# A change to a kernel

A Trainium2 kernel in Tile for eight cores. Each change is traced through the code before it is run; then its result is given, and at the end why.

## The inputs

From the reference program:

~~~python
kernel_name = 'mk_decoder_postln_d1_seqx_r4_eae3f8'
~~~

The reference program's inputs, by name, type and shape, before any split over the cores:

~~~text
x: bfloat16 [64, 128, 256]
ctx_768: bfloat16 [64, 128, 192]
L0_attn_time_decay: bfloat16 [256]
L0_attn_time_first: bfloat16 [256]
L0_attn_Wk: bfloat16 [256, 256]
L0_attn_Wv: bfloat16 [256, 256]
L0_attn_Wr: bfloat16 [256, 256]
L0_attn_Wo: bfloat16 [256, 256]
L0_attn_ln_gamma: bfloat16 [256]
L0_attn_ln_beta: bfloat16 [256]
L0_xattn_Wq: bfloat16 [256, 512]
L0_xattn_Wk: bfloat16 [192, 512]
L0_xattn_Wv: bfloat16 [192, 512]
L0_xattn_Wout: bfloat16 [512, 256]
L0_xattn_bout: bfloat16 [256]
L0_ffn_group_centroids: bfloat16 [8, 256]
L0_ffn_expert_centroids: bfloat16 [32, 256]
L0_ffn_bias: bfloat16 [32]
L0_ffn_wg: bfloat16 [32, 256, 512]
L0_ffn_wu: bfloat16 [32, 256, 512]
L0_ffn_wd: bfloat16 [32, 512, 256]
L0_ffn_sg: bfloat16 [256, 512]
L0_ffn_su: bfloat16 [256, 512]
L0_ffn_sd: bfloat16 [512, 256]
~~~

## The kernel

This version passes the check below. Parts that the changes do not touch are left out, as marked.

~~~python
import numpy as np
import concourse.bass as bass
import concourse.tile as tile
from concourse import mybir
from concourse.masks import make_identity
from concourse.libnrt import ArmIdentity, get_dma_mask_from_physical
F32 = mybir.dt.float32
BF = mybir.dt.bfloat16
I32 = mybir.dt.int32
U32 = mybir.dt.uint32
ALU = mybir.AluOpType
ACT = mybir.ActivationFunctionType
AX = mybir.AxisListType
NT = 8
D = 256
E = 32
CAP = 1280
LCAP = 1024
MAIN = 256
ROW = 132
OOB = 1 << 20
NP, NP3 = 5, 4
RELOAD = (1, 2, 4, 5, 7, 8, 1)
ENG = mybir.EngineType
def input_shard_spec():
    return {}
def kernel(tc, ins, outs):
# ... lines 28 to 30 left out
    xbuf = nc.dram_tensor("xbuf_rows", [E * LCAP, ROW], F32)
    ybuf = nc.dram_tensor("ybuf_rows", [NT * 128 * 4, D], BF)
    with tc.sbuf_pool(name="const", bufs=1) as cp, \
# ... lines 34 to 42 left out
        wgd = ins["L0_ffn_wg"].rearrange("e (kb p) h -> p e kb h", p=128)
        wud = ins["L0_ffn_wu"].rearrange("e (kb p) h -> p e kb h", p=128)
        wdd = ins["L0_ffn_wd"].rearrange("e (kb p) h -> p e kb h", p=128)
        wslots = []
        def weight_slot(pool):
            k = len(wslots)
            wslots.append([pool.tile([128, 2, 2, 512], BF, name="wg%d" % k), pool.tile([128, 2, 2, 512], BF, name="wu%d" % k),
                           pool.tile([128, 2, 4, D], BF, name="wd%d" % k)])
        def load_pair(k, j):
            for t, w in zip(wslots[k], (wgd, wud, wdd)):
                nc.sync.dma_start(out=t[:], in_=w[:, 2 * j:2 * j + 2])
            return wslots[k]
        wpairs = []
        with tc.sbuf_pool(name='pha1', bufs=1, side="right") as ap, tc.sbuf_pool(name='pha2', bufs=3, side="right") as sp:
            a1_cm = tc.sbuf_pool(name='pha3', bufs=1)
            a1 = a1_cm.__enter__()
            x_sb = a1.tile([128, NT, D], BF, name="x_sb")
# ... lines 60 to 62 left out
            vraw = a1.tile([8, 128], BF, name="vraw")
# ... lines 64 to 66 left out
            for n in ("Wk", "Wv", "Wr", "Wo"):
                watt[n] = a1.tile([128, 2, D], BF, name="raw" + n)
                nc.scalar.dma_start(out=watt[n][:], in_=ins["L0_attn_" + n].rearrange("(db p) c -> p db c", p=128))
            ctx_sb = a1.tile([128, NT, 192], BF, name="ctx_sb")
            cv = ins["ctx_768"].rearrange("(i c) t d -> c t i d", c=8)
            nc.sync.dma_start(out=ctx_sb[:], in_=cv[bass.ds(pid_sp, 1)])
            wq = a1.tile([128, 2, 512], BF, name="wq")
            nc.sync.dma_start(out=wq[:], in_=ins["L0_xattn_Wq"].rearrange("(kb p) h -> p kb h", p=128))
            wkx = a1.tile([128, 2, 512], BF, name="wkx")
            wvx = a1.tile([128, 2, 512], BF, name="wvx")
# ... lines 77 to 79 left out
            wout = ap.tile([128, 4, D], BF, name="wout")
            nc.sync.dma_start(out=wout[:], in_=ins["L0_xattn_Wout"].rearrange("(kb p) h -> p kb h", p=128))
            bout = ap.tile([1, D], BF, name="bout")
            nc.sync.dma_start(out=bout[:], in_=ins["L0_xattn_bout"].rearrange("(o d) -> o d", o=1))
            cen = a1.tile([40, D], BF, name="cen")
            nc.sync.dma_start(out=cen[0:8, :], in_=ins["L0_ffn_group_centroids"][:, :])
            nc.sync.dma_start(out=cen[8:40, :], in_=ins["L0_ffn_expert_centroids"][:, :])
            ebias_b = ap.tile([128, E], BF, name="ebias_b")
            nc.sync.dma_start(out=ebias_b[:], in_=ins["L0_ffn_bias"].rearrange("(o d) -> o d", o=1).to_broadcast([128, E]))
            sg = cp.tile([128, 2, 512], BF, name="sg")
            su = cp.tile([128, 2, 512], BF, name="su")
            sd = cp.tile([128, 4, D], BF, name="sd")
# ... lines 92 to 94 left out
            nhalf = cp.tile([128, 8], F32, name="nhalf")
            nc.vector.memset(nhalf[:], -0.5)
            identb = cp.tile([128, 128], BF, name="identb")
            make_identity(nc, identb[:])
            identf = ap.tile([128, 128], F32, name="identf")
            make_identity(nc, identf[:])
            ut = ap.tile([128, 128], BF, name="ut")
            nc.gpsimd.memset(ut[:], 1.0)
            nc.gpsimd.affine_select(out=ut[:], in_=ut[:], compare_op=ALU.is_gt, fill=0.0, base=0,
                                    pattern=[[1, 128]], channel_multiplier=-1)
            ones128 = ap.tile([128, 128], BF, name="ones128")
            nc.vector.memset(ones128[:], 1.0)
            ebase = ap.tile([1, E], BF, name="ebase")
            nc.gpsimd.iota(ebase[:], pattern=[[LCAP, E]], base=0, channel_multiplier=0, allow_small_or_imprecise_dtypes=True)
            eidx = ap.tile([128, E], F32, name="eidx")
            nc.gpsimd.iota(eidx[:], pattern=[[1, E]], base=0, channel_multiplier=0, allow_small_or_imprecise_dtypes=True)
            dest = ap.tile([128, NT, 4], F32, name="dest")
            nc.gpsimd.iota(dest[:], pattern=[[512, NT], [1, 4]], base=0, channel_multiplier=4, allow_small_or_imprecise_dtypes=True)
            rowid = ap.tile([128, 8], F32, name="rowid")
            nc.gpsimd.iota(rowid[:], pattern=[[128, 8]], base=0, channel_multiplier=1, allow_small_or_imprecise_dtypes=True)
            zrow = a1.tile([128, 264], F32, name="zrow")
            nc.vector.memset(zrow[:], 0.0)
            ebias = ap.tile([128, E], F32, name="ebias")
            nc.gpsimd.tensor_copy(ebias[:], ebias_b[:])
            vps = psG.tile([128, 8], BF, name="gg")
            nc.tensor.transpose(vps[:], vraw[:], identb[0:8, 0:8])
            vf = a1.tile([128, 8], F32, name="vf")
            nc.scalar.copy(vf[:], vps[:])
            gamf, betf = vf[:, 4:6], vf[:, 6:8]
            sgv = a1.tile([128, 4], F32, name="sgv")
            nc.scalar.activation(sgv[:], vf[:, 0:4], ACT.Tanh, scale=0.5)
            tdf, tfh = sgv[:, 0:2], sgv[:, 2:4]
            nc.vector.tensor_scalar(tdf, tdf, 0.5, 0.5, ALU.mult, ALU.add)
            nc.vector.tensor_scalar(tfh, tfh, 0.25, 0.25, ALU.mult, ALU.add)
            epsv = cp.tile([128, 2], F32, name="epsv")
            nc.vector.memset(epsv[:, 0:1], 1e-5)
            nc.vector.memset(epsv[:, 1:2], 1e-37)
            selh = ap.tile([128, 4, 128], BF, name="selh")
            nc.vector.memset(selh[:], 0.0)
            for r in range(2):
                nc.gpsimd.affine_select(out=selh[64 * r:64 * r + 4], in_=selh[64 * r:64 * r + 4], compare_op=ALU.not_equal, fill=1.0, base=0,
                                        pattern=[[-1, 4], [0, 128]], channel_multiplier=1)
            nmxs = []
            for q in range(3):
                nmxs.append(ap.tile([128, 2, 64], BF, name="nmx%d" % q))
                nc.vector.memset(nmxs[q][:], 0.0)
            eye8 = a1.tile([32, 8, 8], F32, name="eye8")
            nc.gpsimd.memset(eye8[:], 0.0)
            nc.gpsimd.affine_select(out=eye8[:], in_=eye8[:], compare_op=ALU.not_equal, fill=1.0, base=0,
                                    pattern=[[1, 8], [-1, 8]], channel_multiplier=0)
            mine = ap.tile([32, 8], F32, name="mine")
            pid_v = nc.vector.partition_id()
            nc.vector.tensor_copy(mine[:], eye8[:, bass.ds(pid_v, 1), :].rearrange("p o c -> p (o c)"))
            one32 = ap.tile([32, 128], F32, name="one32")
            nc.vector.memset(one32[:], 1.0)
            zcol = a1.tile([128, 1], F32, name="zcol")
            nc.vector.memset(zcol[:], 0.0)
            Ed = a1.tile([128, 2, 128], F32, name="Ed")
            Fd = a1.tile([128, 2, 128], F32, name="Fd")
            for db in range(2):
                nc.vector.tensor_tensor_scan(Ed[:, db, :], tdf[:, db:db + 1].to_broadcast([128, 128]), zcol[:].to_broadcast([128, 128]), 0.5, ALU.mult, ALU.add)
                nc.vector.tensor_scalar(Fd[:, db, :], Ed[:, db, :], -1.0, tfh[:, db:db + 1], ALU.mult, ALU.add)
            reset = a1.tile([128, 4, 128], F32, name="reset")
            nc.vector.memset(reset[:], 1.0)
            nc.vector.memset(reset[:, :, 0:1], 0.0)
            yz = ybuf[:, :].rearrange("(q p r) d -> q p (r d)", p=128, r=8)
            xz = xbuf[:, :].rearrange("(e q p r) w -> q p e (r w)", e=E, p=128, q=LCAP // MAIN)
            for e in range(0, E, 4):
                nc.sync.dma_start(out=xz[0][:, e:e + 4], in_=zrow[:].unsqueeze(1).to_broadcast([128, 4, 264]))
            for q in range(4):
                nc.sync.dma_start(out=yz[q].rearrange("p (r d) -> p r d", r=4), in_=zrow[:, 0:256].bitcast(BF).unsqueeze(1).to_broadcast([128, 4, 512]))
            for j in range(NP):
                weight_slot(wp)
                wpairs.append(load_pair(j, j))
            wT = {}
            for n in ("Wk", "Wv", "Wr", "Wo"):
                wT[n] = a1.tile([128, 2, D], BF, name=n + "T")
                pt = psG.tile([128, 2, D], BF, name="gg")
# ... lines 173 to 176 left out
            cenf = a1.tile([40, D], F32, name="cenf")
            cjunk = a1.tile([40, D], BF, name="cjunk")
            css = a1.tile([40, 1], F32, name="css")
            nc.vector.tensor_copy(cenf[:], cen[:])
            nc.scalar.activation(cjunk[:], cenf[:], ACT.Square, accum_out=css[:])
            nc.vector.tensor_scalar(css[:], css[:], 1e-24, None, ALU.max)
            nc.gpsimd.tensor_tensor(css[:], css[:], nhalf[0:40, 0:1], ALU.pow)
            nc.vector.tensor_scalar(cenf[:], cenf[:], css[:], None, ALU.mult)
            cT = ap.tile([128, 2, 40], F32, name="cT")
            pc = psG.tile([128, 2, 40], F32, name="gg")
# ... lines 187 to 189 left out
            x1 = cp.tile([128, NT, D], F32, name="x1")
            x2 = cp.tile([128, NT, D], F32, name="x2")
            x2Tb = cp.tile([128, 2, NT * 128], BF, name="x2Tb")
            v_all = ap.tile([128, NT, 8, 65], BF, name="v_all")
            nc.gpsimd.memset(v_all[:, :, :, 64:65], 1.0)
            selacc = ap.tile([128, NT + 1, E], BF, name="selacc")
            nc.vector.memset(selacc[:, 0, :], 0.0)
            cnt_sb = ap.tile([128, NT], F32, name="cnt_sb")
            nc.vector.memset(cnt_sb[:], 0.0)
            scatters = []
            def ln_stats(src, n, tag):
                st = sp.tile([128, n, 6], F32, name=tag + "st")
                mv = sp.tile([128, n, 2], F32, name=tag + "mv")
                for j in range(n):
                    nc.vector.bn_stats(st[:, j, :], src[j])
                    nc.vector.bn_aggr(mv[:, j, :], st[:, j, :])
                rs = sp.tile([128, n], F32, name=tag + "rs")
                nc.vector.tensor_scalar(rs[:], mv[:, :, 1], 1e-5, None, ALU.add)
                nc.gpsimd.tensor_tensor(rs[:], rs[:], nhalf[:, 0:n], ALU.pow)
                return mv, rs
            def stage1(g):
                tl = (2 * g, 2 * g + 1)
                pool, tag = (psT, "tt") if g == 1 else (psG, "gg")
                xn = a1.tile([128, 2, D], BF, name="xn", bufs=2)
# ... lines 214 to 217 left out
                else:
                    nb1 = sp.tile([128, 2], F32, name="l1nb")
# ... lines 220 to 222 left out
                xnT = a1.tile([128, 2, 256], BF, name="xnT", bufs=2)
                pt = pool.tile([128, 2, 256], BF, name=tag)
# ... lines 225 to 229 left out
                for n in ("Wk", "Wv", "Wr"):
                    ps[n] = pool.tile([128, 2, 256], F32, name=tag)
# ... lines 232 to 234 left out
                    if n == "Wk":
                        ksb = a1.tile([128, 512], F32, name="ksb", bufs=2)
                        nc.scalar.copy(ksb[:], ps[n][:].rearrange("p a b -> p (a b)"))
                    if n == "Wv":
                        kv = a1.tile([128, 512], F32, name="kv", bufs=2)
                        nc.vector.tensor_tensor(kv[:], ksb[:], ps[n][:].rearrange("p a b -> p (a b)"), ALU.mult)
                th = a1.tile([128, 512], BF, name="th", bufs=2)
                nc.scalar.activation(th[:], ps["Wr"][:].rearrange("p a b -> p (a b)"), ACT.Tanh, scale=0.5)
                def seg(t):
                    return t[:].rearrange("p (a j b) -> p a j b", a=2, j=2)
                def rows2(t):
                    return t[:].unsqueeze(2).to_broadcast([128, 2, 2, 128])
                nc.vector.tensor_tensor(seg(ksb), seg(kv), rows2(Ed), ALU.mult)
                nc.gpsimd.tensor_tensor(seg(kv), seg(kv), rows2(Fd), ALU.mult)
                S = a1.tile([128, 512], F32, name="S", bufs=2)
# ... lines 250 to 252 left out
                oT = a1.tile([128, 2, 256], BF, name="oT", bufs=2)
                nc.vector.scalar_tensor_tensor(oT[:].rearrange("p a b -> p (a b)"), th[:], 1.0, S[:], ALU.add, ALU.mult)
                pa = pool.tile([128, 2, D], F32, name=tag)
# ... lines 256 to 260 left out
                nb = sp.tile([128, 2], F32, name="l2nb")
                nc.vector.scalar_tensor_tensor(nb[:], mv[:, :, 0], -1.0, rs[:], ALU.mult, ALU.mult)
                x1b = a1.tile([128, 2, D], BF, name="x1b", bufs=2)
# ... lines 264 to 266 left out
            def proj_kv(g):
                tl = (2 * g, 2 * g + 1)
                pool, tag = (psM, "sc") if g < 2 else (psG, "gg")
                cxT = a1.tile([128, 2, 256], BF, name="cxT", bufs=2)
                pt = pool.tile([128, 2, 256], BF, name=tag)
# ... lines 272 to 276 left out
                kT = sp.tile([128, 4, 256], BF, name="kT")
                for h2 in range(2):
                    pk = pool.tile([128, 2, 256], F32, name=tag)
# ... lines 280 to 284 left out
                for j, i in enumerate(tl):
                    js = slice(j * 128, (j + 1) * 128)
                    pv = pool.tile([128, 512], F32, name=tag)
# ... lines 288 to 291 left out
            def proj_q(g, x1b):
                pool, tag = (psT, "tt") if g == 1 else (psG, "gg")
                x1T = a1.tile([128, 2, 256], BF, name="x1T", bufs=2)
                pt = pool.tile([128, 2, 256], BF, name=tag)
# ... lines 296 to 299 left out
                qT = sp.tile([128, 4, 256], BF, name="qT")
                for h2 in range(2):
                    pq = pool.tile([128, 2, 256], F32, name=tag)
# ... lines 303 to 308 left out
            T = {}
            def maxima(i, kT, qT, rs1):
                js = slice((i % 2) * 128, (i % 2 + 1) * 128)
                tt = psT.tile([128, 512], F32, name="tt")
                T[i] = dict(js=js, kT=kT, qT=qT, rs1=rs1[:, i % 2:i % 2 + 1], tt=tt)
                nmx = nmxs[i % 3]
                ss = [psM.tile([128, 4, 128], F32, name="sc") for _ in range(2)]
# ... lines 316 to 323 left out
                nmT = sp.tile([128, 128], BF, name="nmT")
                nc.vector.tensor_copy(nmT[:], pm)
                T[i]["nmT"] = nmT
            def expo(i):
                t = T[i]
                js, kT, qT = t["js"], t["kT"], t["qT"]
                pT = sp.tile([128, 2, 4, 128], BF, name="pT", bufs=2)
                ss = [psM.tile([128, 4, 128], F32, name="sc") for _ in range(2)]
# ... lines 332 to 341 left out
            def values_ln(i):
                t = T[i]
                tt, pT = t["tt"], t["pT"]
                ob = sp.tile([128, 8, 64], BF, name="ob", bufs=2)
                rl = sp.tile([128, 8], F32, name="rl")
                po = psP.tile([128, 7, 65], F32, name="po")
# ... lines 348 to 357 left out
                aT = sp.tile([128, 4, 128], BF, name="aT", bufs=2)
                nc.scalar.copy(aT[:].rearrange("p a b -> p (a b)"), pt)
                pa = psP.tile([128, D], F32, name="po")
# ... lines 361 to 363 left out
                x2p = sp.tile([128, D], F32, name="x2p", bufs=2)
                nc.vector.scalar_tensor_tensor(x2p[:], x1[:, i, :], t["rs1"], pa[:], ALU.mult, ALU.add)
                st = sp.tile([128, 6], F32, name="l3st")
                mv = sp.tile([128, 2], F32, name="l3mv")
                nc.vector.bn_stats(st[:], x2p[:])
                nc.vector.bn_aggr(mv[:], st[:])
                vp = sp.tile([128, 2], F32, name="vp")
                nc.vector.tensor_tensor(vp[:], mv[:, 1:2].to_broadcast([128, 2]), epsv[:], ALU.add)
                rp = sp.tile([128, 2], F32, name="rp")
                nc.gpsimd.tensor_tensor(rp[:], vp[:], nhalf[:, 0:2], ALU.pow)
                nb = sp.tile([128, 1], F32, name="l3nb")
                nc.vector.scalar_tensor_tensor(nb[:], mv[:, 0:1], -1.0, rp[:, 0:1], ALU.mult, ALU.mult)
                nc.scalar.activation(x2[:, i, :], x2p[:], ACT.Identity, scale=rp[:, 0:1], bias=nb[:])
                rows = sp.tile([128, 4, ROW], F32, name="rows")
                rb = rows[:].rearrange("p k w -> p (k w)").bitcast(BF).rearrange("p (k w) -> p k w", k=4)
                nc.scalar.activation(rb[:, :, 0:D], x2p[:].unsqueeze(1).to_broadcast([128, 4, D]), ACT.Identity, scale=rp[:, 0:1], bias=nb[:])
                rinv = sp.tile([128, 1], F32, name="rinv")
# ... lines 381 to 385 left out
                xTf = sp.tile([128, 2, 128], F32, name="xTf", bufs=2)
# ... lines 387 to 392 left out
            def route(i):
# ... lines 394 to 396 left out
                g8 = sp.tile([128, 8], F32, name="g8")
                nc.vector.max(g8[:], gsc[:, 0:8])
                gpen = sp.tile([128, 8], F32, name="gpen")
                nc.vector.tensor_scalar(gpen[:], gsc[:, 0:8], g8[:, 3:4], -1e9, ALU.is_lt, ALU.mult)
                es = sp.tile([128, E], F32, name="es")
# ... lines 402 to 404 left out
                t8 = sp.tile([128, 8], F32, name="t8")
                nc.vector.max(t8[:], es[:])
                i8 = sp.tile([128, 8], U32, name="i8")
                nc.vector.max_index(i8[:], t8[:], es[:])
                nt0 = sp.tile([128, 1], F32, name="nt0")
                nc.vector.tensor_scalar(nt0[:], t8[:, 0:1], -1.0, None, ALU.mult)
                ge = sp.tile([128, 4], F32, name="ge")
                gs = sp.tile([128, 1], F32, name="gs")
                nc.scalar.activation(ge[:], t8[:, 0:4], ACT.Exp, bias=nt0[:], accum_out=gs[:])
                nc.vector.reciprocal(gs[:], gs[:])
                f8 = sp.tile([128, 4], F32, name="f8")
                nc.vector.tensor_copy(f8[:], i8[:, 0:4])
                oh = sp.tile([128, 4, E], F32, name="oh", bufs=2)
                nc.vector.tensor_tensor(oh[:], eidx[:].unsqueeze(1).to_broadcast([128, 4, E]),
                                        f8[:].unsqueeze(2).to_broadcast([128, 4, E]), ALU.is_equal)
                sel = sp.tile([128, E], BF, name="sel")
# ... lines 421 to 431 left out
                slf = sp.tile([128, 4], F32, name="slf")
                nc.vector.tensor_reduce(slf[:], oh[:], AX.X, ALU.add)
                sli = sp.tile([128, 4], I32, name="sli")
# ... lines 435 to 445 left out
            def shared_up(g, hb, hT, slots):
                pg, pu = [sl[:].rearrange("p a b -> p (a b)") if not isinstance(sl, tuple) else sl[0].tile([128, 512], F32, name=sl[1])[:] for sl in slots]
                for p_, w_ in ((pg, sg), (pu, su)):
                    for kb in range(2):
                        nc.tensor.matmul(p_, w_[:, kb, hb * 128:(hb + 1) * 128], x2Tb[:, kb, g * 512:(g + 1) * 512], start=kb == 0, stop=kb == 1)
                sl = shp.tile([128, 512], BF, name="silu", bufs=2)
                nc.scalar.activation(sl[:], pg, ACT.Tanh, scale=0.5)
                return lambda: shared_gate(hb, hT, sl, pg, pu)
            def shared_gate(hb, hT, sl, pg, pu):
                gu = shp.tile([128, 512], F32, name="gu")
                nc.vector.scalar_tensor_tensor(gu[:], sl[:], 1.0, pg, ALU.add, ALU.mult)
                nc.vector.tensor_tensor(hT[:, hb, :], gu[:], pu, ALU.mult)
            def shared_down(g, j, hT, slot):
                i = 4 * g + j
                py = slot[0].tile([128, D], F32, name=slot[1])
                for hb in range(4):
                    nc.tensor.matmul(py[:], hT[:, hb, j * 128:(j + 1) * 128], sd[:, hb, :], start=hb == 0, stop=hb == 3)
                nc.vector.scalar_tensor_tensor(xs[:, i, :], py[:], 0.5, x2[:, i, :], ALU.mult, ALU.add)
            GG, TT, SC, PO = (psG, "gg"), (psT, "tt"), (psM, "sc"), (psP, "po")
            def shared_ffn(g):
                hT = shp.tile([128, 4, 512], BF, name="shT")
                for hb in range(4):
                    shared_up(g, hb, hT, (GG, GG))()
                for j in range(4):
                    shared_down(g, j, hT, GG)
            xs = x1
            G = {}
            def group(g):
                x1b, rs = stage1(g)
                qT = proj_q(g, x1b)
                G[g] = (proj_kv(g), qT, rs)
            group(0)
            group(1)
            for i in range(-1, NT):
# ... lines 480 to 491 left out
                if i == 1:
# ... lines 493 to 497 left out
                    for j in range(NP, NP + NP3):
                        weight_slot(wp3)
                        wpairs.append(load_pair(j, j))
            shared_ffn(0)
            xrv = xbuf[:, :].rearrange("(e r) w -> e r w", e=E)
            def load_rows(b):
                xr = (shp if b in (0, 1, 5, 6) else sp).tile([128, 4, 2, ROW], F32, name="xr", bufs=2 if b in (0, 1, 5, 6) else 3)
                for c in range(2):
                    nc.sync.dma_start(out=xr[:, :, c, :], in_=xrv[4 * b:4 * b + 4, c * 128:c * 128 + 128, :].rearrange("e p w -> p e w"))
                return xr
            xrs = [load_rows(b) for b in range(2)]
            cnt_all = ap.tile([128, 8, NT], F32, name="cnt_all")
            with tc.collective(replica_groups=[list(range(8))], shared_outs=[cnt_all[:]], sems=1) as cc:
                (recv,) = cc.sems
                cc.remote_dma_broadcast_einops(cnt_all[:], cnt_sb[:], remote_sem=recv, repeat="R p f -> S p R f")
                cc.wait_inc(recv, 16, acquire=[cnt_all[:]])
            psG_cm.__exit__(None, None, None)
            psM_cm.__exit__(None, None, None)
            psP_cm.__exit__(None, None, None)
            psT_cm.__exit__(None, None, None)
            psT_cm = tc.psum_pool(name="psX", bufs=2)
            psT = psT_cm.__enter__()
# ... lines 520 to 525 left out
            pus = [psU.tile([128, 2, MAIN], F32, name="pu%d" % h2) for h2 in range(2)]
            ms_cm = tc.manual_schedule(engines={ENG.PE, ENG.DVE, ENG.Activation})
            ms_cm.__enter__()
            hT1 = shp.tile([128, 4, 512], BF, name="shT")
            GG, RT = (psG, "gg"), (psR, "rt")
            gates = [shared_up(1, 0, hT1, (GG, GG)), shared_up(1, 1, hT1, (RT, RT)), shared_up(1, 2, hT1, pus)]
            cn = ap.tile([32, NT, 8], F32, name="cn")
            nc.vector.tensor_copy(cn[:], cnt_all[0:32].rearrange("p c i -> p i c"))
            pre = ap.tile([32, 64], F32, name="pre")
            cnf = cn[:].rearrange("p i c -> p (i c)")
            nc.vector.tensor_tensor_scan(pre[:], one32[:, 0:64], cnf, 0.0, ALU.mult, ALU.add)
            lo = ap.tile([32, 64], F32, name="lo")
            nc.vector.tensor_tensor(lo[:], pre[:], cnf, ALU.subtract)
            nc.vector.tensor_scalar(lo[:], lo[:], float(CAP), None, ALU.min)
            kept = ap.tile([32, 8, NT], F32, name="kept")
            nc.vector.scalar_tensor_tensor(kept[:].rearrange("p c i -> p i c"), pre[:].rearrange("p (i c) -> p i c", c=8), float(CAP),
                                           lo[:].rearrange("p (i c) -> p i c", c=8), ALU.min, ALU.subtract)
            nk = ap.tile([32, 1], F32, name="nk")
            km = ap.tile([32, 8, NT], F32, name="km")
            nc.vector.tensor_tensor(km[:], kept[:], mine[:].unsqueeze(2).to_broadcast([32, 8, NT]), ALU.mult)
            nc.vector.tensor_reduce(nk[:], km[:], AX.XY, ALU.add)
            nkb = ap.tile([32, 128], F32, name="nkb")
            nc.vector.tensor_scalar(nkb[:], one32[:], nk[:], None, ALU.mult)
            gates[0]()
            pn = psT.tile([128, E], F32, name="tr")
            nc.tensor.matmul(pn[:], nkb[:], identf[0:32, 0:32], start=True, stop=True)
            nbc = cp.tile([128, E], F32, name="nbc")
            nc.vector.tensor_copy(nbc[:], pn[:])
            nf = ap.tile([128, 2, E], F32, name="nf")
            nc.vector.tensor_scalar(nf[:, 0, :], nbc[:], 1.0, float(MAIN), ALU.max, ALU.min)
            nc.vector.tensor_scalar(nf[:, 1, :], nbc[:], 128.0, float(D - 1), ALU.is_gt, ALU.mult)
            nc.vector.tensor_scalar(nf[:, 1, :], nf[:, 1, :], 1.0, None, ALU.add)
            nint = cp.tile([128, 2, E], I32, name="nint")
            nc.vector.tensor_copy(nint[:], nf[:])
            mxf = cp.tile([128, 1], F32, name="mxf")
            nc.vector.tensor_reduce(mxf[:], nbc[:], AX.X, ALU.max)
            pen = cp.tile([128, E, 8], F32, name="pen")
            nc.vector.tensor_tensor(pen[:], rowid[:].unsqueeze(1).to_broadcast([128, E, 8]),
                                    nbc[:].unsqueeze(2).to_broadcast([128, E, 8]), ALU.is_ge)
            gates[1]()
            gates.append(shared_up(1, 3, hT1, (GG, GG)))
            nc.scalar.preload_act_table(ACT.Silu)
            gates[2]()
        with tc.sbuf_pool(name='phc', side="right", bufs=2) as sp, tc.sbuf_pool(name='phc1', side="right", bufs=1) as lp:
            yscat = []
            hTs, sls, ysbs = [], [], []
            for q in range(3):
                hTs.append(lp.tile([128, 4, MAIN], BF, name="hT%d" % q))
                nc.gpsimd.memset(hTs[q][:], 0.0)
                sls.append([])
                for h2 in range(2):
                    sls[q].append(lp.tile([128, 2, MAIN], BF, name="sl%d%d" % (q, h2)))
                    nc.gpsimd.memset(sls[q][h2][:], 0.0)
                for _ in range(4):
                    ysbs.append(lp.tile([128, 2, D], BF, name="ysb%d" % len(ysbs)))
                    nc.gpsimd.memset(ysbs[-1][:, 1, :], 0.0)
            def load_counts(et, w, b):
                return nc.values_load_multi_w_load_instructions(
                    nint[0:1, w, 4 * b:4 * b + 4], engines=[et], min_val=1, max_val=MAIN,
                    skip_runtime_bounds_check_because="clamped on the vector engine")[1]
            def set_shapes(eng, base, vals, two):
                regs = [eng.shape_register(base + q) for q in range(4)]
                eng.move_shape(regs, [[(1, v), (MAIN, 2) if two else (1, 1), (1, 1), (1, 1)] for v in vals])
            def sr(eng, e, w):
                return eng.shape_register(e if eng is nc.vector else 16 * w + e % 16)
            def scatter_rows(src, idx):
                s = nc.gpsimd.indirect_dma_start(
                    out=ybuf[:, :], out_offset=bass.IndirectOffsetOnAxis(ap=idx, axis=0),
                    in_=src, in_offset=None, bounds_check=NT * 512 - 1, oob_is_err=False)
                for o in yscat:
                    tc.declare_no_dep(s.ins, o.ins, reason="rows never share a destination")
                yscat.append(s)
            def dests(b, xr):
                di = sp.tile([128, 4, 2], I32, name="di", bufs=8)
                nc.vector.scalar_tensor_tensor(di[:], pen[:, 4 * b:4 * b + 4, 0:2], float(OOB), xr[:, :, :, 128], ALU.mult, ALU.add)
                return di
            def rows_T(e, xr):
                pt = psT.tile([128, 2, MAIN], BF, name="tr")
                xb = xr.rearrange("p c w -> p (c w)").bitcast(BF).rearrange("p (c w) -> p c w", c=2)
                for c in range(2):
                    for kb in range(2):
                        nc.tensor.transpose(pt[:, kb, c * 128:(c + 1) * 128], xb[:, c, kb * 128:(kb + 1) * 128], identb[:])
                xT = sp.tile([128, 2, MAIN], BF, name="xT", bufs=3)
                vr = sr(nc.vector, e, 0)
                nc.vector.tensor_copy(xT[:].shape_from_register(vr), pt[:].shape_from_register(vr))
                return xT
            def gate_up(e, xT, wg, wu):
                hT = hTs[e % 3]
                tr, ar = sr(nc.tensor, e, 0), sr(nc.scalar, e, 0)
                for h2 in range(2):
                    pg = psG.tile([128, 2, MAIN], F32, name="gg")
                    pu = pus[h2]
                    for p_, w_ in ((pg, wg), (pu, wu)):
                        for q in range(2):
                            hb = 2 * h2 + q
                            for kb in range(2):
                                nc.tensor.matmul(p_[:, q, :].shape_from_register(tr), w_[:, kb, hb * 128:(hb + 1) * 128],
                                                 xT[:, kb, :].shape_from_register(tr), start=kb == 0, stop=kb == 1)
                    sl = sls[e % 3][h2]
                    nc.scalar.activation(sl[:].shape_from_register(ar), pg[:].shape_from_register(ar), ACT.Silu)
                    nc.vector.tensor_tensor(hT[:, 2 * h2:2 * h2 + 2, :], sl[:], pu[:], ALU.mult)
            def down(e, xr, di, wd):
                hT, ysb = hTs[e % 3], ysbs[e % 12]
                py = psR.tile([128, 2, D], F32, name="rt")
                tr, ar = sr(nc.tensor, e, 1), sr(nc.scalar, e, 1)
                for c in range(2):
                    for hb in range(4):
                        o_, w_ = py[:, c, :], wd[:, hb, :]
                        if c == 1:
                            o_, w_ = o_.shape_from_register(tr), w_.shape_from_register(tr)
                        nc.tensor.matmul(o_, hT[:, hb, c * 128:(c + 1) * 128], w_, start=hb == 0, stop=hb == 3)
                for c in range(2):
                    o_, i_ = ysb[:, c, :], py[:, c, :]
                    if c == 1:
                        o_, i_ = o_.shape_from_register(ar), i_.shape_from_register(ar)
                    last = nc.scalar.activation(o_, i_, ACT.Copy, scale=xr[:, c, 129:130])
                    scatter_rows(ysb[:, c, :], di[:, c:c + 1])
                return last
            def expert_rows(xr, wg, wu, wd, pen_ap, nck):
                n = nck * 128
                pt = psT.tile([128, 2, n], BF, name="tr")
                xb = xr[:].rearrange("p c w -> p (c w)").bitcast(BF).rearrange("p (c w) -> p c w", c=nck)
                for c in range(nck):
                    for kb in range(2):
                        nc.tensor.transpose(pt[:, kb, c * 128:(c + 1) * 128], xb[:, c, kb * 128:(kb + 1) * 128], identb[:])
                xT = sp.tile([128, 2, n], BF, name="fxT")
                nc.vector.tensor_copy(xT[:], pt[:])
                hT = sp.tile([128, 4, n], BF, name="fhT")
                for h2 in range(2):
                    pg = psG.tile([128, 2, n], F32, name="gg")
                    pu = psG.tile([128, 2, n], F32, name="gg")
                    for p_, w_ in ((pg, wg), (pu, wu)):
                        for q in range(2):
                            hb = 2 * h2 + q
                            for kb in range(2):
                                nc.tensor.matmul(p_[:, q, :], w_[:, kb, hb * 128:(hb + 1) * 128], xT[:, kb, :], start=kb == 0, stop=kb == 1)
                    sl = sp.tile([128, 2, n], BF, name="fsilu")
                    nc.scalar.activation(sl[:], pg[:], ACT.Silu)
                    nc.vector.tensor_tensor(hT[:, 2 * h2:2 * h2 + 2, :], sl[:], pu[:], ALU.mult)
                rfx = xr
                di = sp.tile([128, nck], I32, name="fdi")
                nc.vector.scalar_tensor_tensor(di[:], pen_ap, float(OOB), rfx[:, :, 128], ALU.mult, ALU.add)
                for c in range(nck):
                    py = psR.tile([128, D], F32, name="rt")
                    for hb in range(4):
                        nc.tensor.matmul(py[:], hT[:, hb, c * 128:(c + 1) * 128], wd[:, hb, :], start=hb == 0, stop=hb == 3)
                    ysb = sp.tile([128, D], BF, name="fysb")
                    nc.scalar.activation(ysb[:], py[:], ACT.Copy, scale=rfx[:, c, 129:130])
                    scatter_rows(ysb[:], di[:, c:c + 1])
            xrs += [load_rows(b) for b in range(2, 5)]
            def set_batch(b):
                for eng, et, nw in ((nc.tensor, ENG.PE, 2), (nc.vector, ENG.DVE, 1), (nc.scalar, ENG.Activation, 2)):
                    for w in range(nw):
                        set_shapes(eng, 4 * b if nw == 1 else 16 * w + 4 * (b % 4), load_counts(et, w, b), w == 0 and et != ENG.PE)
            set_batch(0)
            dis = [dests(0, xrs[0])]
            xts = {0: rows_T(0, xrs[0][:, 0]), 1: rows_T(1, xrs[0][:, 1])}
            gates[3]()
            for e in range(E + 1):
                if e < E:
                    if e in (6, 10, 14):
                        xrs.append(load_rows(e // 4 + 4))
                    if e % 4 == 1 and e + 4 < E:
                        set_batch(e // 4 + 1)
                    w = wpairs[e // 2]
                    gate_up(e, xts[e], w[0][:, e % 2], w[1][:, e % 2])
                if e < 4:
                    shared_down(1, e, hT1, RT)
                if e + 2 < E:
                    if (e + 2) % 4 == 0:
                        dis.append(dests((e + 2) // 4, xrs[(e + 2) // 4]))
                    xts[e + 2] = rows_T(e + 2, xrs[(e + 2) // 4][:, (e + 2) % 4])
                if e >= 1:
# ... lines 699 to 701 left out
                    if 0 <= k < len(RELOAD):
                        j = NP + NP3 + k
                        load = nc.sync.dma_start(out=wslots[RELOAD[k]][m][:], in_=(wgd, wud, wdd)[m][:, 2 * j:2 * j + 2])
                        tc.add_manual_dep(load.ins, last.ins.name, mybir.DependencyInfo(mybir.DependencyClass.Sync, mybir.DependencyReason.SCHED_ONLY),
                                          reason="pacing")
                        if m == 0:
                            wpairs.append(wslots[RELOAD[k]])
            ms_cm.__exit__(None, None, None)
            mxi = lp.tile([128, 1], I32, name="mxi")
            nc.vector.scalar_tensor_tensor(mxi[:], ysbs[(E - 1) % 12][:, 0, 0:1], 0.0, mxf[:], ALU.mult, ALU.add)
            mx = nc.values_load(mxi[0:1, 0:1], min_val=0, max_val=LCAP)
            with tc.If(mx > MAIN):
                v8 = sp.tile([128, 8], F32, name="v8", bufs=1)
                nc.vector.max(v8[:], nbc[:])
                e8 = sp.tile([128, 8], U32, name="e8", bufs=1)
                nc.vector.max_index(e8[:], v8[:], nbc[:])
                e8i = sp.tile([128, E], I32, name="e8i", bufs=1)
                nc.vector.memset(e8i[:], 0)
                nc.vector.tensor_copy(e8i[:, 0:8], e8[:])
                over = sp.tile([128, E], F32, name="over", bufs=1)
                nc.vector.tensor_scalar(over[:], nbc[:], float(MAIN), None, ALU.is_gt)
                nov = sp.tile([128, 1], F32, name="nov", bufs=1)
                nc.vector.tensor_reduce(nov[:], over[:], AX.X, ALU.add)
                novi = sp.tile([128, 1], I32, name="novi", bufs=1)
                nc.vector.tensor_copy(novi[:], nov[:])
                src = sp.tile([128, E, 8], F32, name="src", bufs=1)
                nc.gpsimd.iota(src[:], pattern=[[LCAP, E], [128, 8]], base=0, channel_multiplier=1, allow_small_or_imprecise_dtypes=True)
                nc.vector.scalar_tensor_tensor(src[:], pen[:], float(OOB), src[:], ALU.mult, ALU.add)
                def rest_of(ei):
                    wg = sp.tile([128, 2, 512], BF, name="fwg", bufs=1)
                    wu = sp.tile([128, 2, 512], BF, name="fwu", bufs=1)
                    wd = sp.tile([128, 4, D], BF, name="fwd", bufs=1)
                    nc.sync.dma_start(out=wg[:], in_=wgd[:, bass.ds(ei, 1)].rearrange("p o k h -> p (o k) h"))
                    nc.sync.dma_start(out=wu[:], in_=wud[:, bass.ds(ei, 1)].rearrange("p o k h -> p (o k) h"))
                    nc.sync.dma_start(out=wd[:], in_=wdd[:, bass.ds(ei, 1)].rearrange("p o k h -> p (o k) h"))
                    penf = sp.tile([128, 8], F32, name="penf", bufs=1)
                    nc.vector.tensor_copy(penf[:], pen[:, bass.ds(ei, 1), :].rearrange("p o c -> p (o c)"))
                    srcf = sp.tile([128, 8], I32, name="srcf", bufs=1)
                    nc.vector.tensor_copy(srcf[:], src[:, bass.ds(ei, 1), :].rearrange("p o c -> p (o c)"))
                    def chunk(c):
                        xr = sp.tile([128, 1, ROW], F32, name="fxr", bufs=1)
                        nc.vector.memset(xr[:], 0.0)
                        nc.gpsimd.indirect_dma_start(
                            out=xr[:, 0, :], out_offset=None, in_=xbuf[:, :],
                            in_offset=bass.IndirectOffsetOnAxis(ap=srcf[:, c:c + 1], axis=0),
                            bounds_check=E * LCAP - 1, oob_is_err=False)
                        expert_rows(xr, wg, wu, wd, penf[:, c:c + 1], 1)
                    chunk(MAIN // 128)
                    with tc.If(mx > MAIN + 128):
                        for c in range(MAIN // 128 + 1, LCAP // 128):
                            chunk(c)
                nx = nc.values_load(novi[0:1, 0:1], min_val=0, max_val=E)
                with tc.If(nx > 8) as many:
                    with tc.For_i(0, E, 1) as ei:
                        rest_of(ei)
                with many.Else():
                    with tc.For_i(0, nx, 1) as j:
                        rest_of(nc.values_load(e8i[0:1, bass.ds(j, 1)], min_val=0, max_val=E - 1))
            everys = []
            for k in (0, 3, 6):
                for t in wslots[k]:
                    everys.append(t[:].rearrange("p a b c -> p (a b c)").rearrange("p (r i d) -> p r i d", r=8, i=1))
            everys = everys[:NT]
            yv = ybuf[:, :].rearrange("(i p k) d -> i p (k d)", p=128, k=4)
            nc.scalar.preload_act_table(ACT.Sqrt)
            shp_cm.__exit__(None, None, None)
            tp_cm = tc.sbuf_pool(name='tail', bufs=1)
            tp = tp_cm.__enter__()
            NPC = NT
            fins = [tp.tile([128, 1, D], BF, name="fin%d" % q) for q in range(NPC)]
            ov = out.rearrange("(q r) t d -> q t r d", r=8)
            ybs, l4 = [], {}
            for i in range(NT):
                ybs.append(tp.tile([128, 4, D], BF, name="yb", bufs=6))
                nc.sync.dma_start(out=ybs[i][:].rearrange("p k d -> p (k d)"), in_=yv[i])
            def sum_stats(i):
                pf = psG.tile([128, D], F32, name="gg")
                for k in range(4):
                    nc.tensor.matmul(pf[:], identb[:], ybs[i][:, k, :], start=k == 0, stop=k == 3)
                nc.vector.tensor_tensor(xs[:, i, :], pf[:], xs[:, i, :], ALU.add)
                st = tp.tile([128, 6], F32, name="l4st%d" % i)
                mv = tp.tile([128, 2], F32, name="l4mv%d" % i)
                rs = tp.tile([128, 2], F32, name="l4rs%d" % i)
                nc.vector.bn_stats(st[:], xs[:, i, :])
                nc.vector.bn_aggr(mv[:], st[:])
                nc.scalar.activation(rs[:, 0:1], mv[:, 1:2], ACT.Sqrt, bias=epsv[:, 0:1])
                l4[i] = mv, rs
            def normalise(i):
                mv, rs = l4[i]
                nc.vector.reciprocal(rs[:, 0:1], rs[:, 0:1])
                nc.vector.scalar_tensor_tensor(rs[:, 1:2], mv[:, 0:1], -1.0, rs[:, 0:1], ALU.mult, ALU.mult)
                nc.scalar.activation(fins[i][:, 0, :], xs[:, i, :], ACT.Identity, scale=rs[:, 0:1], bias=rs[:, 1:2])
            with tc.collective(replica_groups=[list(range(8))], shared_outs=everys, sems=NPC) as cc:
                with tc.manual_schedule(engines={ENG.DVE, ENG.Activation, ENG.PE}):
                    for i in range(NT):
                        sum_stats(i)
                        if i != 1:
                            normalise(max(i - 1, 0))
                    normalise(NT - 1)
                for arm in tc.SwitchCoreId([ENG.Pool], n=128):
                    core = {ArmIdentity(k, n=128).logical: k for k in range(arm - arm % 8, arm - arm % 8 + 8)}
                    me = arm.logical % 8
# ... lines 804 to 808 left out
                    if me == 0:
                        inc = sum(get_dma_mask_from_physical(k, dst).bit_count() for k in core.values())
                        for q in range(NPC):
                            cc.wait_inc(cc.sems[q], inc, acquire=[everys[q]])
                for r in tc.Switch({ENG.SP: pid_sp}, 8):
                    if r == 0:
                        for q in range(NPC):
                            nc.sync.dma_start(out=ov[q], in_=everys[q][:, :, 0])
            tp_cm.__exit__(None, None, None)
            wp3_cm.__exit__(None, None, None)
            psU_cm.__exit__(None, None, None)
            psG_cm.__exit__(None, None, None)
            psR_cm.__exit__(None, None, None)
            psT_cm.__exit__(None, None, None)
~~~

## The check

Each version is built for the chip and then run in the instruction-level simulator with its race detector on. The run must end, and the outputs must be finite and agree with the reference within bounds. A version can fail by a data race, a semaphore race, a deadlock, NaN or inf, wrong values, a read of memory that it has not written, or a refusal by the build. The simulator fills memory that was never written with NaN and refuses most reads of bytes that still belong to an earlier tile. Tile gives a tile its slot at its first write; tiles of one tag take their slots in the order in which the code first writes them, while other ready work may be reordered; a deadlock over slots is found when the kernel is built. The race detector takes semaphore waits and drains, with what follows from them, as order. Queue order serves between TensorE's matmuls and transposes, except in the row-tile case below; on another engine it does not order a compute instruction's write after an earlier compute instruction's read, whatever the distance. It also counts as data races, when nothing orders them, two engines on one PSUM bank and 32-partition quadrant, reads included; two matmuls from different row tiles of one tiling mode into one bank and quadrant; and two Pool instructions in which different Q7 cores both read or both write the same 16 partitions, the cores being counted from each operand's start partition. A wait on an engine's compute instruction covers its earlier compute instructions. Most reads of SBUF or PSUM bytes last written under another tensor's name are refused, padding included.

## Change 1, to the kernel above

~~~diff
--- before.py
+++ after.py
@@ -166,6 +166,9 @@
             for j in range(NP):
                 weight_slot(wp)
                 wpairs.append(load_pair(j, j))
+            xz2 = xbuf[:, :].rearrange("(e q p) w -> q p e w", p=128, q=LCAP // 128)[MAIN // 128]
+            for e in range(0, E, 8):
+                nc.sync.dma_start(out=xz2[:, e:e + 8], in_=zrow[:, 0:ROW].unsqueeze(1).to_broadcast([128, 8, ROW]))
             wT = {}
             for n in ("Wk", "Wv", "Wr", "Wo"):
                 wT[n] = a1.tile([128, 2, D], BF, name=n + "T")
@@ -562,6 +565,10 @@
             pen = cp.tile([128, E, 8], F32, name="pen")
             nc.vector.tensor_tensor(pen[:], rowid[:].unsqueeze(1).to_broadcast([128, E, 8]),
                                     nbc[:].unsqueeze(2).to_broadcast([128, E, 8]), ALU.is_ge)
+            rowx = cp.tile([128, 1], F32, name="rowx")
+            nc.vector.tensor_copy(rowx[:], rowid[:, MAIN // 128:MAIN // 128 + 1])
+            ex = cp.tile([128, E], F32, name="ex")
+            nc.vector.tensor_copy(ex[:], eidx[:])
             gates[1]()
             gates.append(shared_up(1, 3, hT1, (GG, GG)))
             nc.scalar.preload_act_table(ACT.Silu)
@@ -677,6 +684,34 @@
                 for eng, et, nw in ((nc.tensor, ENG.PE, 2), (nc.vector, ENG.DVE, 1), (nc.scalar, ENG.Activation, 2)):
                     for w in range(nw):
                         set_shapes(eng, 4 * b if nw == 1 else 16 * w + 4 * (b % 4), load_counts(et, w, b), w == 0 and et != ENG.PE)
+            def top_expert():
+                v8 = lp.tile([128, 8], F32, name="v8")
+                nc.vector.max(v8[:], nbc[:])
+                e8 = lp.tile([128, 8], U32, name="e8")
+                nc.vector.max_index(e8[:], v8[:], nbc[:])
+                e8i = lp.tile([128, E], I32, name="e8i")
+                nc.vector.memset(e8i[:], 0)
+                nc.vector.tensor_copy(e8i[:, 0:8], e8[:])
+                over = lp.tile([128, E], F32, name="over")
+                nc.vector.tensor_scalar(over[:], nbc[:], float(MAIN), None, ALU.is_gt)
+                nov = lp.tile([128, 1], F32, name="nov")
+                nc.vector.tensor_reduce(nov[:], over[:], AX.X, ALU.add)
+                most = lp.tile([128, 1], F32, name="most")
+                nc.vector.tensor_scalar(most[:], mxf[:], float(MAIN + 128), float(E), ALU.is_gt, ALU.mult)
+                nc.vector.tensor_tensor(most[:], most[:], nov[:], ALU.max)
+                mosti = lp.tile([128, 1], I32, name="mosti")
+                nc.vector.tensor_copy(mosti[:], most[:])
+                pen0 = lp.tile([128, 1], F32, name="pen0")
+                nc.vector.tensor_tensor(pen0[:], rowx[:], v8[:, 0:1], ALU.is_ge)
+                novi = lp.tile([128, 1], I32, name="novi")
+                nc.vector.tensor_copy(novi[:], nov[:])
+                return e8i, novi, mosti, pen0
+            def top_weights(ei):
+                w = []
+                for n, sh, d_ in (("fwg", [128, 2, 512], wgd), ("fwu", [128, 2, 512], wud), ("fwd", [128, 4, D], wdd)):
+                    w.append(sp.tile(sh, BF, name=n, bufs=1))
+                    nc.sync.dma_start(out=w[-1][:], in_=d_[:, bass.ds(ei, 1)].rearrange("p o k h -> p (o k) h"))
+                return w
             set_batch(0)
             dis = [dests(0, xrs[0])]
             xts = {0: rows_T(0, xrs[0][:, 0]), 1: rows_T(1, xrs[0][:, 1])}
@@ -691,6 +726,13 @@
                     gate_up(e, xts[e], w[0][:, e % 2], w[1][:, e % 2])
                 if e < 4:
                     shared_down(1, e, hT1, RT)
+                if e == 4:
+                    e8i, novi, mosti, pen0 = top_expert()
+                    top = nc.values_load(e8i[0:1, 0:1], engines=[ENG.SP], min_val=0, max_val=E - 1,
+                                         skip_runtime_bounds_check_because="an index of a maximum")
+                    wtop = top_weights(top)
+                    xtop = sp.tile([128, 1, ROW], F32, name="xtop", bufs=1)
+                    nc.sync.dma_start(out=xtop[:, 0, :], in_=xrv[bass.ds(top, 1), MAIN:MAIN + 128, :].rearrange("e p w -> p (e w)"))
                 if e + 2 < E:
                     if (e + 2) % 4 == 0:
                         dis.append(dests((e + 2) // 4, xrs[(e + 2) // 4]))
@@ -711,52 +753,44 @@
             nc.vector.scalar_tensor_tensor(mxi[:], ysbs[(E - 1) % 12][:, 0, 0:1], 0.0, mxf[:], ALU.mult, ALU.add)
             mx = nc.values_load(mxi[0:1, 0:1], min_val=0, max_val=LCAP)
             with tc.If(mx > MAIN):
-                v8 = sp.tile([128, 8], F32, name="v8", bufs=1)
-                nc.vector.max(v8[:], nbc[:])
-                e8 = sp.tile([128, 8], U32, name="e8", bufs=1)
-                nc.vector.max_index(e8[:], v8[:], nbc[:])
-                e8i = sp.tile([128, E], I32, name="e8i", bufs=1)
-                nc.vector.memset(e8i[:], 0)
-                nc.vector.tensor_copy(e8i[:, 0:8], e8[:])
-                over = sp.tile([128, E], F32, name="over", bufs=1)
-                nc.vector.tensor_scalar(over[:], nbc[:], float(MAIN), None, ALU.is_gt)
-                nov = sp.tile([128, 1], F32, name="nov", bufs=1)
-                nc.vector.tensor_reduce(nov[:], over[:], AX.X, ALU.add)
-                novi = sp.tile([128, 1], I32, name="novi", bufs=1)
-                nc.vector.tensor_copy(novi[:], nov[:])
-                src = sp.tile([128, E, 8], F32, name="src", bufs=1)
-                nc.gpsimd.iota(src[:], pattern=[[LCAP, E], [128, 8]], base=0, channel_multiplier=1, allow_small_or_imprecise_dtypes=True)
-                nc.vector.scalar_tensor_tensor(src[:], pen[:], float(OOB), src[:], ALU.mult, ALU.add)
-                def rest_of(ei):
-                    wg = sp.tile([128, 2, 512], BF, name="fwg", bufs=1)
-                    wu = sp.tile([128, 2, 512], BF, name="fwu", bufs=1)
-                    wd = sp.tile([128, 4, D], BF, name="fwd", bufs=1)
-                    nc.sync.dma_start(out=wg[:], in_=wgd[:, bass.ds(ei, 1)].rearrange("p o k h -> p (o k) h"))
-                    nc.sync.dma_start(out=wu[:], in_=wud[:, bass.ds(ei, 1)].rearrange("p o k h -> p (o k) h"))
-                    nc.sync.dma_start(out=wd[:], in_=wdd[:, bass.ds(ei, 1)].rearrange("p o k h -> p (o k) h"))
-                    penf = sp.tile([128, 8], F32, name="penf", bufs=1)
-                    nc.vector.tensor_copy(penf[:], pen[:, bass.ds(ei, 1), :].rearrange("p o c -> p (o c)"))
-                    srcf = sp.tile([128, 8], I32, name="srcf", bufs=1)
-                    nc.vector.tensor_copy(srcf[:], src[:, bass.ds(ei, 1), :].rearrange("p o c -> p (o c)"))
-                    def chunk(c):
-                        xr = sp.tile([128, 1, ROW], F32, name="fxr", bufs=1)
-                        nc.vector.memset(xr[:], 0.0)
-                        nc.gpsimd.indirect_dma_start(
-                            out=xr[:, 0, :], out_offset=None, in_=xbuf[:, :],
-                            in_offset=bass.IndirectOffsetOnAxis(ap=srcf[:, c:c + 1], axis=0),
-                            bounds_check=E * LCAP - 1, oob_is_err=False)
-                        expert_rows(xr, wg, wu, wd, penf[:, c:c + 1], 1)
-                    chunk(MAIN // 128)
-                    with tc.If(mx > MAIN + 128):
-                        for c in range(MAIN // 128 + 1, LCAP // 128):
-                            chunk(c)
-                nx = nc.values_load(novi[0:1, 0:1], min_val=0, max_val=E)
-                with tc.If(nx > 8) as many:
-                    with tc.For_i(0, E, 1) as ei:
-                        rest_of(ei)
-                with many.Else():
-                    with tc.For_i(0, nx, 1) as j:
-                        rest_of(nc.values_load(e8i[0:1, bass.ds(j, 1)], min_val=0, max_val=E - 1))
+                expert_rows(xtop, *wtop, pen0[:], 1)
+                mo = nc.values_load(mosti[0:1, 0:1], min_val=0, max_val=E)
+                with tc.If(mo > 1):
+                    isx = sp.tile([128, E], F32, name="isx", bufs=1)
+                    e8f = sp.tile([128, 1], F32, name="e8f", bufs=1)
+                    nc.vector.tensor_copy(e8f[:], e8i[:, 0:1])
+                    nc.vector.tensor_scalar(isx[:], ex[:], e8f[:], None, ALU.is_equal)
+                    nc.vector.tensor_tensor(pen[:, :, MAIN // 128], pen[:, :, MAIN // 128], isx[:], ALU.max)
+                    src = sp.tile([128, E, 8], F32, name="src", bufs=1)
+                    nc.gpsimd.iota(src[:], pattern=[[LCAP, E], [128, 8]], base=0, channel_multiplier=1, allow_small_or_imprecise_dtypes=True)
+                    nc.vector.scalar_tensor_tensor(src[:], pen[:], float(OOB), src[:], ALU.mult, ALU.add)
+                    def rest_of(ei):
+                        for t, d_ in zip(wslots[2], (wgd, wud, wdd)):
+                            nc.sync.dma_start(out=t[:, 0:1], in_=d_[:, bass.ds(ei, 1)])
+                        wg, wu, wd = [t[:, 0] for t in wslots[2]]
+                        penf = sp.tile([128, 8], F32, name="penf", bufs=1)
+                        nc.vector.tensor_copy(penf[:], pen[:, bass.ds(ei, 1), :].rearrange("p o c -> p (o c)"))
+                        srcf = sp.tile([128, 8], I32, name="srcf", bufs=1)
+                        nc.vector.tensor_copy(srcf[:], src[:, bass.ds(ei, 1), :].rearrange("p o c -> p (o c)"))
+                        def chunk(c):
+                            xr = sp.tile([128, 1, ROW], F32, name="fxr", bufs=1)
+                            nc.vector.memset(xr[:], 0.0)
+                            nc.gpsimd.indirect_dma_start(
+                                out=xr[:, 0, :], out_offset=None, in_=xbuf[:, :],
+                                in_offset=bass.IndirectOffsetOnAxis(ap=srcf[:, c:c + 1], axis=0),
+                                bounds_check=E * LCAP - 1, oob_is_err=False)
+                            expert_rows(xr, wg, wu, wd, penf[:, c:c + 1], 1)
+                        chunk(MAIN // 128)
+                        with tc.If(mx > MAIN + 128):
+                            for c in range(MAIN // 128 + 1, LCAP // 128):
+                                chunk(c)
+                    nx = nc.values_load(novi[0:1, 0:1], min_val=0, max_val=E)
+                    with tc.If(nx > 8) as many:
+                        with tc.For_i(0, E, 1) as ei:
+                            rest_of(ei)
+                    with many.Else():
+                        with tc.For_i(0, nx, 1) as j:
+                            rest_of(nc.values_load(e8i[0:1, bass.ds(j, 1)], min_val=0, max_val=E - 1))
             everys = []
             for k in (0, 3, 6):
                 for t in wslots[k]:
~~~

### Trace

**Step 1. Hunks in order.**
- H1: four more SP DMAs write zeros from `zrow` into `xbuf` through `xz2`.
- H2: `rowx` [128,1] and `ex` [128,32], both F32, are added in `cp`.
- H3: `top_expert` uses nine small `lp` tiles; `top_weights` uses `fwg`, `fwu`, `fwd` in `sp`, all bufs=1.
- H4: at `e == 4`, an SP register load, three weight DMAs, and a row DMA into `xtop`.
- H5: the overflow block runs `expert_rows(xtop, ...)` first. The general loop moves under `If(mo > 1)`, with its weights in `wslots[2]` and column 2 of `pen` changed.

Partly left-out bodies (scatter in `values_ln`/`route`, the lines after `if e >= 1`) are not guessed at.

**Step 2. Is the new zero fill the right shape and range?** `"(e q p) w"` with p=128 and q=8 gives e=32, which is 32·1024 rows. Index `MAIN // 128` = 2 selects rows 1024e+256 to 1024e+383. Each output slice is [128, 8, 132]. The input `zrow[:, 0:132]`, unsqueezed and broadcast, is [128, 8, 132], and `zrow` has 264 columns, memset earlier. First trip covers e=0..7, last e=24..31. The old `xz[0]` covers rows 0..255 of each expert, so the two ranges are disjoint and meet at 256.

**Step 3. Can a row scatter be overwritten by a late zero?** The zero DMAs are traced before `group(0)` and before any routed row exists. Both sides name `xbuf_rows`, so access history gives the write-after-write edge. The Trainium skill says two DMAs need a completion wait even on one queue; Tile generates it from that edge. The scatter line is unseen. No printed line removes the edge.

**Step 4. New constants.** `rowid` is 128c+p, so `rowx` = 256+p. `eidx` is 0..31 on every partition. Both sources live in `ap`, and both copies are made before that pool closes, beside `pen`, which is likewise allocated from `cp` there. Growth is about 160 bytes.

**Step 5. `top_expert` on DVE.** `nbc` is [128,32], written from `pn` with equal values on all partitions. `max` writes `v8` and `max_index` writes `e8`. `e8i` is memset to 0, then columns 0:8 are copied. `over` and `nov` count the experts above 256. `most` = max(32·(mxf>384), nov), with `mxf` from the earlier reduce. `pen0` = (256+p ≥ v8[0]). Every operand is SBUF starting at partition 0, so no quadrant mismatch arises. Same-engine read-after-write needs a wait, and all these are tile accesses whose semaphores Tile emits. `novi` and `mosti` are written here, before their loads.

**Step 6. SP load and dynamic DMAs.** `top` is loaded on SP only and used only by `nc.sync` DMAs. Its range is 0..31. `xrv[bass.ds(top, 1), 256:384, :]` becomes [128, 132], matching `xtop[:, 0, :]`. Were those bytes written? Each row 1024·top+256+p was zeroed by `xz2` or later replaced by a token row. Rows of 132 floats are covered in full. Weights: [128,1,2,512] becomes [128,2,512], and [128,1,4,256] becomes [128,4,256]; both match.

**Step 7. Could SP and DVE wait on each other?** The SP load needs `e8i`, whose DVE chain follows `gate_up(4)`. That needs pair 2, loaded early, and `xrs[1]`, loaded before the phase. At e=4, rows for 2..4 were requested before the loop, and `load_rows(5)` is requested at e=6, after. `sp` tag `xr` has bufs=3 for batches 2, 3, 4; the new tiles use other tags, so no slot is taken. Reload pacing waits on activation results that do not need `top`. Nothing earlier on DVE needs the new DMAs, so no cycle appears.

**Step 8. First chunk of the top expert.** `expert_rows(xtop, *wtop, pen0[:], 1)` with n=128: `xb` is [128,1,264] in BF, and transposes take columns 0..255. `di` = pen0·1048576 + field 128, shape [128,1]. For count 300, rows p<44 keep their destination; p=44 gives 300≥300, hence out of bounds. Unused rows have zero data and scale, so they remain finite. Bounds check 4095 drops them. `yscat` declares no order among scatters; is that still true? Destinations are token-slot rows, each held by one row of `xbuf`, and the main pass handled only slots 0..255.

**Step 9. Is any overflow case skipped?** Count 300 with nov=1: most=1, so the inner block is skipped and the first chunk covers it. Count 384: `is_gt` 384 is false, and rows 256..383 suffice. Count 385: most=32, entered. Two experts above 256: most=2, entered. `nov=0` cannot enter `mx > MAIN`.

**Step 10. Is the top chunk done twice?** `isx` marks the top expert and column 2 of `pen` becomes 1 there. `src` gains 1048576, beyond 32767, so the gather skips it and leaves the memset zeros. `penf` copies the same 1, so its scatter is dropped too. Columns 3..7 are unchanged and are run when mx>384. `e8f` is F32 [128,1], written on all partitions from `e8i`. `dests` readers of `pen` precede this write in tile history.

**Step 11. May `wslots[2]` be overwritten?** RELOAD puts pair 10 in slot 2, consumed at e=20, 21. No later entry of RELOAD is 2. The `everys` list takes slots 0, 3, 6 only. `t[:, 0:1]` is [128,1,2,512], or [128,1,4,256] for `wd`, matching the source. `t[:, 0]` gives the three-dimensional operand that `expert_rows` indexes. Reads and DMA writes across loop trips are on tracked tiles, and the back edge is a full barrier.

**Step 12. Removed waits and space.** The removed DVE operations were replaced before the branch. The three weight tiles only move. Additions are `xtop` (544 bytes), `isx`, `e8f` and the rest, while old `sp` tiles disappear: growth near 1 KiB. A total cannot be formed from the printed lines. One more loaded value, `mo`, is held per engine; nothing printed shows a shortage.

**Step 13. Weighing.** No certain fault was found. The riskiest new access is the unconditional `xtop` read of rows 256..383, closed by the `xz2` DMAs covering precisely those rows for all 32 experts. Remaining risk is space or registers at build, and an unseen exception in scatter dependencies. The forecast is a pass.

Verdict before the run: it passes the check (chance of passing: 81 in 100).

### Result

The version passed the check.

## Why change 1 passed

A near version deadlocked:

~~~text
concourse.bass_interp.DeadlockException: Deadlock detected!
Tile xr_2716 (needed by I-2717, InstDMACopy from kernel.py::509) is waiting for a slot of tag 'xr' (without tag= or offset=, a tile's tag is its name) of pool 'shp' (bufs=2); all of that tag's slots are held by xr_2014, xr_2017.
If the tiles on a line above must be live at the same time, raise bufs= for their tag or give some of them another tag.
Core 0, ins I-2117, BassTilePoolBoundary (release boundary of pool pha1) from kernel.py::56 deadlocked waiting for instruction I-2562, InstTensorTensor from kernel.py::701 to complete in instruction I-2117
[cut]
~~~

From that version to this one (the hunks that bear on the fault; 2 others are left out):

~~~diff
--- before.py
+++ after.py
@@ -566,4 +566,8 @@
             nc.vector.tensor_tensor(pen[:], rowid[:].unsqueeze(1).to_broadcast([128, E, 8]),
                                     nbc[:].unsqueeze(2).to_broadcast([128, E, 8]), ALU.is_ge)
+            rowx = cp.tile([128, 1], F32, name="rowx")
+            nc.vector.tensor_copy(rowx[:], rowid[:, MAIN // 128:MAIN // 128 + 1])
+            ex = cp.tile([128, E], F32, name="ex")
+            nc.vector.tensor_copy(ex[:], eidx[:])
             gates[1]()
             gates.append(shared_up(1, 3, hT1, (GG, GG)))
@@ -699,9 +703,9 @@
                 nc.vector.tensor_copy(mosti[:], most[:])
                 pen0 = lp.tile([128, 1], F32, name="pen0")
-                nc.vector.tensor_tensor(pen0[:], rowid[:, MAIN // 128:MAIN // 128 + 1], v8[:, 0:1], ALU.is_ge)
+                nc.vector.tensor_tensor(pen0[:], rowx[:], v8[:, 0:1], ALU.is_ge)
                 novi = lp.tile([128, 1], I32, name="novi")
                 nc.vector.tensor_copy(novi[:], nov[:])
                 return e8i, novi, mosti, pen0
-            def rest_weights(ei):
+            def top_weights(ei):
                 w = []
                 for n, sh, d_ in (("fwg", [128, 2, 512], wgd), ("fwu", [128, 2, 512], wud), ("fwd", [128, 4, D], wdd)):
@@ -756,5 +760,5 @@
                     e8f = sp.tile([128, 1], F32, name="e8f", bufs=1)
                     nc.vector.tensor_copy(e8f[:], e8i[:, 0:1])
-                    nc.vector.tensor_scalar(isx[:], eidx[:], e8f[:], None, ALU.is_equal)
+                    nc.vector.tensor_scalar(isx[:], ex[:], e8f[:], None, ALU.is_equal)
                     nc.vector.tensor_tensor(pen[:, :, MAIN // 128], pen[:, :, MAIN // 128], isx[:], ALU.max)
                     src = sp.tile([128, E, 8], F32, name="src", bufs=1)
~~~

`rowid` and `eidx` are tiles of `ap`, pool `pha1` on the right side, and that pool closes before `phc` and `phc1` open on the same side. The easiest place to break is therefore a read of either tile after the close.

This version copies both into `cp` while `pha1` is open: `nc.vector.tensor_copy(rowx[:], rowid[:, MAIN // 128:MAIN // 128 + 1])` and the same for `ex`. At `e == 4` and in the overflow block it reads only `rowx` and `ex`.

The near version computed `pen0` from `rowid` at `e == 4`. Its message shows the release boundary of `pha1`, I-2117, waiting for I-2562, an `InstTensorTensor` from line 701. Counted from the hunk header `-699,9`, line 701 of the near version is that `pen0` line. The DVE order is fixed by `tc.manual_schedule`, so I-2562 stands behind the first experts' work. That work uses `phc` and `phc1` tiles, which likely need the space that I-2117 releases, so the cycle closes. The `xr` line, where `xr_2716` waits for slots held by `xr_2014` and `xr_2017`, is likely a consequence.

The message shows the release waiting for this one late access. That it waits for every access to the pool's tiles is how Tile builds releases: each depends on all accessors of its tile. The near version's `eidx` read in the overflow block would hold the same boundary; that read alone was not run.

On a chip. No chip run of this version is shown, and a pass in the simulator leaves that open.

The trace in hindsight. The forecast was right. Step 4 is the one that touches the cause: "both copies are made before that pool closes". It did not say that a later read would hold the release of `pha1`. Step 7 looked for a cycle only through loads and `xr` slots, and step 13 named the `xtop` read as riskiest, so the real risk was met only in part.

Recounted: 160 bytes in `cp`, 544 for `xtop`, about 960 in all; count 300 keeps p<44; slot 2 holds pair 10.

Step 3 rested partly on the left-out scatter and step 7 on the left-out lines before the reloads. The pass settles the doubts of steps 12 and 13 about space and registers in the build.

To carry over. When a change moves a computation past the close of a pool, list each operand's pool. A late read under a fixed engine order can hold the old pool's release while earlier work on that engine needs the freed space; copying the values to a longer-lived pool before the close avoids this.
